# A change to a kernel

A Trainium2 kernel in Tile for eight cores. Each change is traced through the code before it is run; then its result is given, and at the end why.

## The inputs

From the reference program:

~~~python
kernel_name = 'mk_adaln_d1_jaxref_r8_401119'
_drawn_inputs = setup_float32
def setup_float32(seed: int=0):
    np.random.seed(seed)
    _w = jnp.asarray
    def _L0_attn_setup():
        import jax, jax.numpy as jnp
        import numpy as np
        B, SQ, H = (2, 256, 256)
        NH = 16
        HN = H // NH
        key = jax.random.key(0)
        ks = jax.random.split(key, 6)
        query = jax.random.normal(ks[0], (B, SQ, H), dtype=jnp.float32)
        k_in = jax.random.normal(ks[1], (B, SQ, H), dtype=jnp.float32)
        v_in = jax.random.normal(ks[2], (B, SQ, H), dtype=jnp.float32)
        Wqkv = jax.random.normal(ks[3], (3 * H, H), dtype=jnp.float32) * (1.0 / np.sqrt(H))
        Wproj = jax.random.normal(ks[4], (H, H), dtype=jnp.float32) * (1.0 / np.sqrt(H))
        bproj = jnp.zeros((H,), dtype=jnp.float32)
        return {'query': query, 'key': k_in, 'value': v_in, 'Wqkv': Wqkv, 'Wproj': Wproj, 'bproj': bproj}
    _L0_attn_in = _L0_attn_setup()
    def _L0_ffn_setup():
        import jax, jax.numpy as jnp
        import numpy as np
        TOP_K = 2
        key = jax.random.key(0)
        ks = jax.random.split(key, 4)
        G, S, F, E, H = (4, 256, 256, 8, 256)
        return {'x': jax.random.normal(ks[0], (G, S, F), dtype=jnp.float32), 'router_logits': jax.random.normal(ks[1], (F, E), dtype=jnp.float32) * 0.02, 'gating_einsum': jax.random.normal(ks[2], (E, 2, H, F), dtype=jnp.float32) * 0.02, 'linear': jax.random.normal(ks[3], (E, H, F), dtype=jnp.float32) * 0.02, 'per_expert_scale': jnp.ones((E,), dtype=jnp.float32), 'router_scale': jnp.ones((F,), dtype=jnp.float32)}
    _L0_ffn_in = _L0_ffn_setup()
    _L0_c = _w((lambda *s: np.random.randn(*s).astype(np.float32) * 0.05)(4, 256))
    _L0_wmod = _w((lambda *s: np.random.randn(*s).astype(np.float32) * 0.05)(256, 6 * 256) * 256 ** (-0.5))
    _d = {'L0_attn_query': _L0_attn_in['query'], 'L0_attn_key': _L0_attn_in['key'], 'L0_attn_value': _L0_attn_in['value'], 'L0_attn_Wqkv': _L0_attn_in['Wqkv'], 'L0_attn_Wproj': _L0_attn_in['Wproj'], 'L0_attn_bproj': _L0_attn_in['bproj'], 'L0_ffn_router_logits': _L0_ffn_in['router_logits'], 'L0_ffn_gating_einsum': _L0_ffn_in['gating_einsum'], 'L0_ffn_linear': _L0_ffn_in['linear'], 'L0_ffn_per_expert_scale': _L0_ffn_in['per_expert_scale'], 'L0_ffn_router_scale': _L0_ffn_in['router_scale'], 'L0_c': _L0_c, 'L0_wmod': _L0_wmod}
    _x0 = _d['L0_attn_query']
    _d['L0_attn_query'] = jax.random.normal(jax.random.fold_in(jax.random.key(0), 1), (4, 512, 256), dtype=_x0.dtype)
    del _x0
    return _d
def setup_float32(seed=0):
    import zlib
    import numpy as np
    out = dict(_drawn_inputs(seed))
    spreads = {'L0_attn_bproj': (0.0, 0.326),
     'L0_ffn_per_expert_scale': (1.0, 0.6),
     'L0_ffn_router_scale': (1.0, 0.6)}
    factors = {'L0_ffn_router_logits': 8.0, 'L0_ffn_gating_einsum': 8.0, 'L0_ffn_linear': 8.0}
    for name, (base, spread) in spreads.items():
        noise = np.random.default_rng([zlib.crc32(name.encode()), seed]).standard_normal(out[name].shape)
        drawn = base * np.exp(spread * noise) if base else spread * noise
        out[name] = jnp.asarray(drawn.astype(out[name].dtype))
    for name, factor in factors.items():
        out[name] = (out[name] * factor).astype(out[name].dtype)
    return out
def setup_inputs():
    return {k: jnp.asarray(v).astype(jnp.bfloat16) for k, v in setup_float32(0).items()}
~~~

## The kernel

This version passes the check below. Lines that stand in the diff are not repeated here, as marked.

~~~python
import concourse.bass as bass
import concourse.tile as tile
from concourse import mybir
from concourse.masks import make_identity
from concourse.replica_groups import get_cc_xor_peer_info
BF = mybir.dt.bfloat16
F32 = mybir.dt.float32
U32 = mybir.dt.uint32
# ... lines 9 to 14 stand in the diff
    base = arm.logical - arm.logical % 8
    total = 0
    for r in range(1, 8):
        p = get_cc_xor_peer_info(base + r, r, node_id_4=arm.node_id_4)
        total += bin(p.peer_dma_mask).count("1")
    return total
def kernel(tc, ins, outs):
    nc = tc.nc
    with (
        tc.sbuf_pool(name="sb", bufs=1) as sb,
        tc.sbuf_pool(name="wk", bufs=2) as wk,
        tc.psum_pool(name="psS", bufs=2) as psS,
        tc.psum_pool(name="psT", bufs=2) as psT,
        tc.psum_pool(name="psC", bufs=2) as psC,
        tc.manual_schedule(),
    ):
        _body(tc, nc, ins, outs, sb, wk, psS, psT, psC)
# ... lines 32 to 41 stand in the diff
    c4 = T("c4", [4, 256], BF)
    S.dma_start(out=c4[:], in_=ins["L0_c"][:, :])
    load_x(0)
    wm = T("wm", [128, 2, 1536], BF)
    wmod = ins["L0_wmod"].rearrange("(c p) n -> p c n", p=128)
    xT = T("xT", [128, 4, 2, 512], BF)
    def load_xT(b):
# ... lines 49 to 68 stand in the diff
    load_x(3)
    load_xT(3)
    SY.dma_start(out=wm[:, :, 512:1536], in_=wmod[:, :, 512:1536])
    xo = T("xo", [128, 2, 256], BF)
    SY.dma_start(
        out=xo[:],
        in_=x[bass.ds(bq, 1), bass.ds(half * 256, 256), :].rearrange("o (t p) f -> p (o t) f", p=128),
    )
    wp = T("wp", [128, 2, 256], BF)
    SY.dma_start(out=wp[:], in_=ins["L0_attn_Wproj"].rearrange("(c p) n -> p c n", p=128))
    wg = T("wg", [128, 8, 2, 512], BF)
    wl = T("wl", [128, 8, 2, 256], BF)
    ge = ins["L0_ffn_gating_einsum"].rearrange("e g h f -> e (g h) f")
    for e in range(8):
        SY.dma_start_transpose(out=wg[:, e, :, :], in_=ge[e])
    for j in range(2):
        SY.dma_start(out=wl[:, 4 * j : 4 * j + 4], in_=ins["L0_ffn_linear"][4 * j : 4 * j + 4].rearrange("e (c p) f -> p e c f", p=128))
    ident = T("ident", [128, 128], BF)
    make_identity(nc, ident[:])
    wT = T("wT", [128, 2, 384], BF)
    V.memset(wT[:], 0.0)
    cen = T("cen", [128, 2, 256], BF)
    V.memset(cen[:], -1.0 / 256)
    for c in range(2):
        V.tensor_tensor(cen[:, c, 128 * c : 128 * c + 128], ident[:], cen[:, c, 128 * c : 128 * c + 128], ALU.add)
    Vs = T("Vs", [128, 4, 4, 4, 17], BF)
    V.memset(Vs[:], 1.0)
    ones = T("ones", [128, 128], BF)
    V.memset(ones[:], 1.0)
    eps5 = T("eps5", [128, 1])
    V.memset(eps5[:], 1e-5)
    onesf = T("onesf", [128, 128])
    G.memset(onesf[:], 1.0)
    econst = T("econst", [128, 1])
    G.memset(econst[:], E_)
    mhalf = T("mhalf", [128, 4])
    G.memset(mhalf[:], -0.5)
    iota8 = T("iota8", [128, 8])
    G.iota(iota8[:], [[1, 8]], channel_multiplier=0, allow_small_or_imprecise_dtypes=True)
    bp = T("bp", [128, 2, 1], BF)
    bpb = T("bpb", [128, 256], BF)
    rl = T("rl", [128, 2, 8], BF)
    rs = T("rs", [128, 2, 1], BF)
    pes = T("pes", [128, 8], BF)
    with nc.allow_non_contiguous_dma(reason="tiny vectors"):
        G.dma_start(out=rs[:], in_=ins["L0_ffn_router_scale"].rearrange("(c p o) -> p c o", p=128, o=1))
        G.dma_start(out=rl[:], in_=ins["L0_ffn_router_logits"].rearrange("(c p) e -> p c e", p=128))
# ... lines 116 to 126 stand in the diff
    def stats(b, ts=range(4)):
        for t in ts:
            V.bn_stats(st[b][:, t, :], xs[:, b, t, :])
    def rst(b, act):
        for t in range(4):
            V.bn_aggr(mv[b][:, t, :], st[b][:, t, :])
        if act:
            S.activation(rstd[b][:, :, 0], mv[b][:, :, 1], AF.Ln, bias=eps5[:])
            S.activation(rsb[b][:], rstd[b][:, :, 0], AF.Exp, scale=-0.5)
            S.activation(rstd[b][:, :, 0], rstd[b][:, :, 0], AF.Exp, scale=-0.5)
        else:
            V.tensor_scalar(rstd[b][:, :, 0], mv[b][:, :, 1], 1e-5, None, ALU.add)
# ... lines 139 to 153 stand in the diff
        if eng is S:
            S.copy(Wb[:, b], pwb[:, :, 0:320])
# ... lines 156 to 179 stand in the diff
    pcf = pc[:].rearrange("p c k -> p (c k)")
    S.activation(ec[:], pcf, AF.Exp, scale=-1.0)
    V.tensor_scalar(ec[:], ec[:], 1e30, 1.0, ALU.min, ALU.add)
    V.reciprocal(ec[:], ec[:])
    sc = T("sc", [128, 8])
    V.tensor_tensor(sc[:], ec[:], pcf, ALU.mult)
    schl = T("schl", [128, 2, 2, 4], BF)
    scv = sc[:].rearrange("p (c k) -> p c k", c=2)
    V.tensor_copy(schl[:, :, 0, :], scv)
# ... lines 189 to 195 stand in the diff
    sa = T("modA", [128, 4, 4])
    V.tensor_copy(sa[:], pm[:, :, 4:8])
    V.tensor_tensor(sa[:], sa[:], pm[:, :, 0:4], ALU.add)
    ca1 = T("ca1", [128, 2, 4])
# ... lines 200 to 206 stand in the diff
    for j, k in enumerate((1, 0)):
        S.copy(wT[:, :, 128 * j : 128 * j + 128].rearrange("p c (i d) -> p c i d", i=4)[:, :, :, 0:16], pw[:, k].rearrange("p c (i d) -> p c i d", i=4))
    S.copy(wT[:, :, 256:384].rearrange("p c (j v) -> p c j v", j=2), pw[:, 2].unsqueeze(2).to_broadcast([128, 2, 2, 64]))
# ... lines 210 to 216 stand in the diff
        P.matmul(pqb[:, 4:8], wT[:, c, 256:384], sab[:, c, :], start=(c == 0), stop=(c == 1))
    qb = T("qb", [128, 4])
    vb = T("vb", [128, 2, 1])
    S.copy(qb[:], pqb[:, 0:4])
    for j in range(2):
        S.copy(vb[64 * j : 64 * j + 64, :, 0], pqb[64 * j : 64 * j + 64, 4:8].rearrange("p (c j) -> p c j", j=2)[:, :, j])
    qkv_q(0)
    wmodb(1, S)
    stats(1)
    rst(1, False)
    units = [(0, 0), (0, 1), (1, 0), (1, 1), (2, 0), (3, 0), (2, 1), (3, 1)]
    PTs = {}
    pctx = {}
# ... lines 230 to 237 stand in the diff
                P.matmul(
                    ps[:, h, 128 * kc : 128 * kc + 128],
                    KT[32 * i : 32 * i + 16, b, 128 * kc : 128 * kc + 128],
                    QT[32 * i : 32 * i + 16, b, 128 * qt : 128 * qt + 128],
                    start=True, stop=True,
                )
        S.activation(PTs[k][:, 2 * hp : 2 * hp + 2].rearrange("p h k q -> p h (k q)"), ps[:], AF.Exp, scale=0.25)
# ... lines 245 to 261 stand in the diff
        V.tensor_scalar(tmp, g, 0.0, 0.5, ALU.is_ge, ALU.subtract)
        V.tensor_scalar(o, g, -1.0, None, ALU.mult)
        V.tensor_tensor(o, o, g, ALU.max)
        V.scalar_tensor_tensor(o, o, 0.25, tmp, ALU.max, ALU.mult)
    modB = T("modB", [128, 8, 1])
    ga = T("ga", [128, 2, 1])
    gtmp = T("gtmp", [128, 2, 1])
    cb1 = T("cb1", [128, 2, 1])
    sbm = modB
    gab = T("gab", [128, 256])
    gbb = T("gbb", [128, 256])
    gt1 = T("gt1", [128, 256])
# ... lines 274 to 280 stand in the diff
        V.tensor_copy(modB[:], pm2[:, :, 1:2])
        V.tensor_tensor(modB[:], modB[:], pm2[:, :, 0:1], ALU.add)
        clampsign(ga[:], modB[:, 0:2, :], gtmp[:])
        G.tensor_scalar(cb1[:], modB[:, 4:6, :], 1.0, None, ALU.add)
# ... lines 285 to 291 stand in the diff
                P.matmul(pgb[:], schl[:, c, hl, bass.ds(pbq, 1)].to_broadcast([128, 128]), wm[:, c, col : col + 256], start=(n == 0), stop=(n == 3))
                n += 1
        clampsign(o, pgb[:], gt1[:])
# ... lines 295 to 301 stand in the diff
        V.tensor_tensor(WpT[:, :, 0:256], pwp[:], gab[:].unsqueeze(1).to_broadcast([128, 2, 256]), ALU.mult)
        G.tensor_tensor(bgab[:], bpb[:], gab[:], ALU.mult)
        for t in range(2):
            G.tensor_tensor(xob[:, t], bgab[:], xo[:, t], ALU.add)
    rsl = T("rsl", [128, 2, 1])
    RA = T("RA", [128, 2, 16])
    R0 = T("R0", [128, 2, 8])
    R1 = T("R1", [128, 2, 8])
    R1h = T("R1h", [128, 2, 2, 8], BF)
    R2 = T("R2", [128, 2, 8])
    R2h = T("R2h", [128, 2, 2, 8], BF)
    RB = T("RB", [128, 2, 8])
    prs = T("prs", [128, 16])
    xoT = T("xoT", [128, 2, 256], BF)
    xr = T("xr", [128, 2, 8])
    pesf = T("pesf", [128, 8])
    def prepC():
        G.tensor_scalar(rsl[:], rs[:], 1.0 / 16, None, ALU.mult)
        for c in range(2):
            G.tensor_scalar(R0[:, c], rl[:, c], rsl[:, c], None, ALU.mult)
# ... lines 322 to 328 stand in the diff
        V.scalar_tensor_tensor(R1[:], prs[:, 0:8].unsqueeze(1).to_broadcast([128, 2, 8]), -1.0 / 256, RA[:, :, 0:8], ALU.mult, ALU.add)
        G.tensor_copy(R1h[:, :, 0, :], R1[:])
        G.tensor_tensor(R1h[:, :, 1, :], R1[:], R1h[:, :, 0, :], ALU.subtract)
        for c in range(2):
            G.tensor_scalar(R2[:, c], R1[:, c], ga[:, c], None, ALU.mult)
# ... lines 334 to 346 stand in the diff
                for hl in range(2):
                    P.matmul(prw[:, c, :], wp[:, fc, 128 * c : 128 * c + 128], R2h[:, fc, hl, :], start=(n == 0), stop=(n == 3))
                    n += 1
        for t in range(2):
            for c in range(2):
                P.matmul(prw[:, 2 + t, :], onesf[:], RB[:, c], start=(c == 0), stop=False)
            n = 0
            for c in range(2):
                for hl in range(2):
                    P.matmul(prw[:, 2 + t, :], xoT[:, c, 128 * t : 128 * t + 128], R1h[:, c, hl, :], start=False, stop=(n == 3))
                    n += 1
        V.tensor_copy(WpT[:, :, 256:264], prw[:, 0:2])
        V.tensor_tensor(WpT[:, :, 264:272], prw[:, 0:2], WpT[:, :, 256:264], ALU.subtract)
        V.tensor_copy(xr[:], prw[:, 2:4])
    x2 = T("x2", [128, 2, 256])
    h2T = T("h2T", [128, 2, 2, 128], BF)
# ... lines 363 to 371 stand in the diff
        st2, mv2, ve, r2 = W1("st2", n=6), W1("mv2", n=2), W1("ve"), W1("r2")
        V.bn_stats(st2[:], x2[:, qt])
        V.bn_aggr(mv2[:], st2[:])
        V.tensor_scalar(ve[:], mv2[:, 1:2], 1e-5, None, ALU.add)
        G.tensor_tensor(r2[:], ve[:], mhalf[:, 0:1], ALU.pow)
        lg = W1("lg", n=8)
        V.tensor_tensor(lg[:], py[:, 256:264], xr[:, qt], ALU.add)
# ... lines 379 to 385 stand in the diff
            S.activation(h2T[:, qt, 0, :], pt[:, 0, :], AF.Identity, bias=sbm[:, 2], scale=cb1[:, 0])
        else:
            V.tensor_scalar(h2T[:, qt, 0, :], pt[:, 0, :], cb1[:, 0], sbm[:, 2], ALU.mult, ALU.add)
        V.tensor_scalar(h2T[:, qt, 1, :], pt[:, 1, :], cb1[:, 1], sbm[:, 3], ALU.mult, ALU.add)
        ch[qt] = (lg, r2)
    def chain_b(qt):
        lg, r2 = ch[qt]
        V.scalar_tensor_tensor(lg[:], lg[:], r2[:], prs[:, 8:16], ALU.mult, ALU.add)
        m8, i8, i8f = W1("m8", n=8), W1("i8", U32, 8), W1("i8f", n=2)
        hsq = W1("hsq", BF, 256)
# ... lines 396 to 402 stand in the diff
        ms, rr, dl, ee, w1, w2 = W1("ms"), W1("rr"), W1("dl"), W1("ee"), W1("w1"), W1("w2")
        V.tensor_scalar(ms[:], pss[:, 0:1], 1.0 / 256, 1e-6, ALU.mult, ALU.add)
        G.tensor_tensor(rr[:], ms[:], mhalf[:, 0:1], ALU.pow)
        A, B = W1("A", n=8), W1("B", n=8)
        V.scalar_tensor_tensor(A[:], iota8[:], i8f[:, 0:1], pesf[:], ALU.is_equal, ALU.mult)
        V.scalar_tensor_tensor(B[:], iota8[:], i8f[:, 1:2], pesf[:], ALU.is_equal, ALU.mult)
        ch[qt] = (m8, rr, dl, ee, w1, w2, A, B)
    def chain_c(qt):
        m8, rr, dl, ee, w1, w2, A, B = ch[qt]
        V.tensor_scalar(dl[:], m8[:, 1:2], m8[:, 0:1], rr[:], ALU.subtract, ALU.mult)
        G.tensor_tensor(ee[:], econst[:], dl[:], ALU.pow)
    def chain_d(qt):
        m8, rr, dl, ee, w1, w2, A, B = ch[qt]
        V.tensor_scalar(w1[:], ee[:], 1.0, None, ALU.add)
        V.reciprocal(w1[:], w1[:])
        V.tensor_tensor(w2[:], w1[:], ee[:], ALU.mult)
        V.tensor_scalar(A[:], A[:], w1[:], None, ALU.mult)
# ... lines 420 to 448 stand in the diff
            for c in range(2):
                k = ep * 4 + e1 * 2 + c
                P.matmul(pas[qt][:], a2[:, e1, c, :], wl[:, 2 * ep + e1, c, :], start=(k == 0), stop=(k == 15))
    def fin(qt):
        yo = W1("yo", n=256)
        V.scalar_tensor_tensor(yo[:], pas[qt][:], 2.0, gbb[:], ALU.mult, ALU.mult)
# ... lines 455 to 460 stand in the diff
            for arm in tc.SwitchCoreId([mybir.EngineType.Pool], n=128):
# ... lines 462 to 473 stand in the diff
    score(0, 0)
    score(0, 1)
    bc(1)
    score(1, 0)
    qkv_k(1)
    qkv_q(1)
    score(1, 1)
    pv(0)
    wmodb(2, V)
    stats(2)
    rst(2, False)
    score(2, 0)
    pv(1)
    bc(2)
    score(2, 1)
    qkv_k(2)
    qkv_q(2)
    wmodb(3, V)
    stats(3)
    rst(3, False)
    score(3, 0)
    prepA()
    pv(2)
    score(3, 1)
    bc(3)
    score(4, 0)
    pv(3)
    qkv_k(3)
    qkv_q(3)
    score(4, 1)
    gate_bc(gab[:], 512)
    G.tensor_scalar(gab[:], gab[:], 2.0, None, ALU.mult)
    prepB()
    score(5, 0)
    pv(4)
    prepC()
    score(5, 1)
    ctxfin(0, 0)
    prepD()
    score(6, 0)
    pv(5)
    ctxfin(0, 1)
    score(6, 1)
    chain_a(0, False)
    gate_bc(gbb[:], 1280)
    score(7, 0)
    pv(6)
    ctxfin(1, 0)
    for q in range(2):
# ... lines 523 to 529 stand in the diff
    chain_c(0)
    gate(0, 1)
    chain_a(1, True)
    chain_d(0)
    lin(0, 0)
    gate(0, 2)
    lin(0, 1)
    chain_b(1)
    gate(0, 3)
    chain_c(1)
    lin(0, 2)
    lin(0, 3)
    gate(1, 0)
    fin(0)
    chain_d(1)
    send(0)
    gate(1, 1)
    lin(1, 0)
    gate(1, 2)
    lin(1, 1)
    gate(1, 3)
    lin(1, 2)
# ... lines 552 to 554 stand in the diff
~~~

## The check

Each version is built for the chip and then run in the instruction-level simulator with its race detector on. The run must end, and the outputs must be finite and agree with the reference within bounds. A version can fail by a data race, a semaphore race, a deadlock, NaN or inf, wrong values, a read of memory that it has not written, or a refusal by the build. The simulator fills memory that was never written with NaN and refuses most reads of bytes that still belong to an earlier tile. Tile gives a tile its slot at its first write; tiles of one tag take their slots in the order in which the code first writes them, while other ready work may be reordered; a deadlock over slots is found when the kernel is built. The race detector takes semaphore waits and drains, with what follows from them, as order. Queue order serves between TensorE's matmuls and transposes, except in the row-tile case below; on another engine it does not order a compute instruction's write after an earlier compute instruction's read, whatever the distance. It also counts as data races, when nothing orders them, two engines on one PSUM bank and 32-partition quadrant, reads included; two matmuls from different row tiles of one tiling mode into one bank and quadrant; and two Pool instructions in which different Q7 cores both read or both write the same 16 partitions, the cores being counted from each operand's start partition. A wait on an engine's compute instruction covers its earlier compute instructions. Most reads of SBUF or PSUM bytes last written under another tensor's name are refused, padding included.

## Change 1, to the kernel above

~~~diff
--- before.py
+++ after.py
@@ -9,6 +9,206 @@
 ALU = mybir.AluOpType
 AF = mybir.ActivationFunctionType
 E_ = 2.718281828459045
+class _Op:
+    __slots__ = ("eng", "fn", "dur", "lat", "reads", "writes", "dma", "preds", "succs", "level", "idx", "start", "end")
+class _Plan:
+    def __init__(self):
+        self.ops, self.tags, self.of_tile = [], {}, {}
+        self.last_pe = None
+    def tile(self, pool, shape, dt, name, tag=None, bufs=2, own=False):
+        lst = self.tags.setdefault((id(pool), tag or name), [[], 0])
+        if len(lst[0]) < bufs:
+            nm = f"{tag or name}_{len(lst[0])}"
+            if tag in ("T", "C"):
+                t = pool.tile([128, 512], F32, name=nm, tag=nm, bufs=1)
+            else:
+                t = pool.tile(shape, dt, name=nm, tag=nm, bufs=1)
+            lst[0].append(t)
+        t = lst[0][lst[1] % bufs]
+        lst[1] += 1
+        if tag not in ("T", "C"):
+            return t
+        n = 1
+        for d in shape[1:]:
+            n *= d
+        v = t[:, 0:n] if dt == F32 else t[:, 0 : (n + 1) // 2].bitcast(dt)
+        v = v[:, 0:n]
+        if len(shape) == 3:
+            v = v.rearrange("p (a b) -> p a b", a=shape[1])
+        elif len(shape) == 4:
+            v = v.rearrange("p (a b c) -> p a b c", a=shape[1], b=shape[2])
+        return v
+    @staticmethod
+    def region(a):
+        dims = list(a.ap)
+        pstride, pn = dims[0]
+        if not isinstance(a.offset, int):
+            return (a.name, 0, 128, 0, 1 << 30)
+        p0 = a.offset // pstride if pstride else 0
+        f0 = a.offset - p0 * pstride
+        span = sum(s * (n - 1) for s, n in dims[1:]) + 1
+        esz = 4 if a.dtype in (F32, U32) else 2
+        return (a.name, p0, p0 + pn, f0 * esz, (f0 + span) * esz)
+    @staticmethod
+    def hit(x, y):
+        return x[0] == y[0] and x[1] < y[2] and y[1] < x[2] and x[3] < y[4] and y[3] < x[4]
+    def add(self, eng, fn, dur, lat, reads, writes, dma=None):
+        o = _Op()
+        o.eng, o.fn, o.dur, o.lat, o.dma = eng, fn, dur, lat, dma
+        o.reads, o.writes = reads, writes
+        o.preds, o.succs, o.idx = {}, [], len(self.ops)
+        self.ops.append(o)
+        return o
+    def engine(self, nc_eng, name):
+        plan = self
+        class E:
+            def __getattr__(self, m):
+                def call(*a, **k):
+                    plan.record(nc_eng, name, m, a, k)
+                return call
+        return E()
+    def record(self, nc_eng, eng, m, a, k):
+        aps = [v for v in list(a) + list(k.values()) if hasattr(v, "ap") and hasattr(v, "offset")]
+        out = k["out"] if "out" in k else a[0]
+        ins_ = [v for v in aps if v is not out]
+        onchip = [v for v in ins_ if str(v.space).find("DRAM") < 0]
+        writes = [self.region(out)] if str(out.space).find("DRAM") < 0 else []
+        reads = [self.region(v) for v in onchip]
+        if m == "matmul" and not k.get("start", True):
+            reads += writes
+        n = 1
+        for d in out.shape[1:]:
+            n *= d
+        psum = any("PS" in str(v.space).upper() for v in aps)
+        f32 = any(v.dtype in (F32, U32) for v in aps if v.shape[1:] and v.shape[-1] > 1)
+        nptr = sum(1 for v in ins_ if v.free_size() == 1)
+        dma = None
+        if "dma" in m:
+            size = n * out.shape[0] * 2
+            dma = max(size / 345e3, 0.02) if "transpose" not in m else size / 292e3
+            dur, lat = 0.45, 0.9
+            if eng == "Pool":
+                dur = 0.6
+        elif eng == "PE":
+            cols = n
+            kk = ins_[0].shape[0]
+            dur = max(cols / 2.0e3, 0.03)
+            if kk <= 32 and m == "matmul":
+                dur *= 0.5
+            if ins_[0].dtype == F32:
+                dur *= 4
+            lat = 0.26
+        elif eng == "ACT":
+            dur, lat = (61 + n if psum else 112 + n) / 1.2e3 + 0.09 * nptr, 0.28
+            if m == "preload_act_table_set":
+                dur = 1.283
+        elif eng == "DVE":
+            if m == "reciprocal":
+                cyc = 62 + 6.2 * n
+            elif psum or f32 or "scalar_tensor" in m or m.startswith("bn"):
+                cyc = 64 + n
+            elif m in ("tensor_scalar", "tensor_copy", "memset"):
+                cyc = 66 + n / 4
+            else:
+                cyc = 66 + n / 2
+            if m == "bn_stats":
+                cyc = 66 + ins_[0].free_size()
+            dur, lat = cyc / 960 + 0.04 * nptr, 0.2
+        else:
+            if k.get("op", a[-1] if a else None) == ALU.pow:
+                dur = 0.37 + 0.137 * n
+            elif m == "memset":
+                dur = n / 1180
+            elif m == "tensor_scalar":
+                dur = 0.1 + n * 0.0028 + 0.09 * nptr
+            else:
+                dur = 0.12 + n * 0.0021
+            lat = 0.2
+        fn = lambda: getattr(nc_eng, m)(*a, **k)
+        if m == "matmul":
+            if not k.get("start", True) and self.last_pe is not None and self.ops[-1] is self.last_pe and self.last_pe.writes == writes:
+                q, f0 = self.last_pe, self.last_pe.fn
+                q.fn = lambda: (f0(), fn())
+                q.dur += dur
+                q.reads += reads
+                return
+        o = self.add(eng, fn, dur, lat, reads, writes, dma)
+        if eng == "PE":
+            self.last_pe = o
+    def build(self):
+        last_w, touched = {}, {}
+        for o in self.ops:
+            names = {r[0] for r in o.reads + o.writes}
+            for nme in names:
+                info = self.of_tile.get(nme)
+                if info and nme not in touched:
+                    lst, j, bufs = info
+                    if j >= bufs:
+                        for q in touched.get(lst[j - bufs], []):
+                            o.preds[q.idx] = min(o.preds.get(q.idx, 9), q.lat)
+            for kind, regs in (("r", o.reads), ("w", o.writes)):
+                for r in regs:
+                    for q in touched.get(r[0], []):
+                        if q is o:
+                            continue
+                        raw = any(self.hit(r, w) for w in q.writes)
+                        war = kind == "w" and any(self.hit(r, w) for w in q.reads)
+                        if raw or war:
+                            o.preds[q.idx] = max(o.preds.get(q.idx, 0), q.lat if raw else 0.08)
+            for nme in names:
+                touched.setdefault(nme, []).append(o)
+        for o in self.ops:
+            for i, l in list(o.preds.items()):
+                q = self.ops[i]
+                if q.eng == o.eng and q.dma is None:
+                    o.preds[i] = 0.0 if o.eng == "PE" else min(l, 0.09)
+                q.succs.append(o)
+        for o in reversed(self.ops):
+            o.level = o.dur + (o.dma or 0) + max((o_s.level + o_s.preds[o.idx] for o_s in o.succs), default=0.0)
+    def issue(self, strict=()):
+        self.build()
+        free, dma_free = {}, 0.0
+        todo = list(self.ops)
+        npred = {o.idx: len(o.preds) for o in todo}
+        ready = [o for o in todo if not npred[o.idx]]
+        est = {o.idx: 0.0 for o in ready}
+        ptr = {e: [o for o in todo if o.eng == e] for e in strict}
+        order = []
+        while ready:
+            best = None
+            engs = {}
+            for o in ready:
+                if o.eng in ptr and ptr[o.eng][0] is not o:
+                    continue
+                engs.setdefault(o.eng, []).append(o)
+            for e, lst in engs.items():
+                f = free.get(e, 0.0)
+                t = max(f, min(est[o.idx] for o in lst))
+                cand = max((o for o in lst if est[o.idx] <= t + 0.03), key=lambda o: (o.level, -o.idx))
+                s = max(f, est[cand.idx])
+                if best is None or s < best[0]:
+                    best = (s, cand)
+            s, o = best
+            ready.remove(o)
+            if o.eng in ptr:
+                ptr[o.eng].pop(0)
+            o.start = s
+            free[o.eng] = s + o.dur
+            o.end = s + o.dur
+            if o.dma is not None:
+                b = max(o.end + 0.65, dma_free)
+                dma_free = b + o.dma
+                o.end = dma_free
+            order.append(o)
+            for q in o.succs:
+                est[q.idx] = max(est.get(q.idx, 0.0), o.end + q.preds[o.idx])
+                npred[q.idx] -= 1
+                if not npred[q.idx]:
+                    ready.append(q)
+        assert len(order) == len(self.ops)
+        for o in order:
+            o.fn()
+        return order
 def input_shard_spec():
     return {}
 def _peer_total(arm):
@@ -32,10 +232,15 @@
 def _body(tc, nc, ins, outs, sb, wk, psS, psT, psC):
     out = outs[0]
     x = ins["L0_attn_query"]
-    V, S, P, G, SY = nc.vector, nc.scalar, nc.tensor, nc.gpsimd, nc.sync
+    plan = _Plan()
+    V, S, P, G, SY = (plan.engine(e, n) for e, n in ((nc.vector, "DVE"), (nc.scalar, "ACT"), (nc.tensor, "PE"), (nc.gpsimd, "Pool"), (nc.sync, "SP")))
+    nc.scalar.preload_act_table_set("natural_log_exp_and_others")
+    apid = nc.scalar.partition_id()
+    pid = nc.sync.partition_id()
+    ppid = nc.tensor.partition_id()
+    vpid = nc.vector.partition_id()
     def T(name, shape, dt=F32):
         return sb.tile(shape, dt, name=name)
-    S.preload_act_table_set("natural_log_exp_and_others")
     xs = T("xs", [128, 4, 4, 256], BF)
     def load_x(b):
         SY.dma_start(out=xs[:, b], in_=x[b].rearrange("(t p) f -> p t f", p=128))
@@ -49,20 +254,16 @@
         SY.dma_start_transpose(out=xT[:, b], in_=x[b])
     wq = T("wq", [64, 3, 256], BF)
     wqv = ins["L0_attn_Wqkv"].rearrange("(i b c d) f -> b i d c f", i=4, b=4, c=3, d=16)
-    apid = S.partition_id()
     for i in range(4):
         S.dma_start(out=wq[16 * i : 16 * i + 16], in_=wqv[bass.ds(apid // 2, 1), i].rearrange("o d c f -> (o d) c f"))
     SY.dma_start(out=wm[:, :, 0:512], in_=wmod[:, :, 0:512])
     load_xT(0)
     load_x(1)
     load_xT(1)
-    pid = SY.partition_id()
     bq = pid // 2
     half = pid % 2
-    ppid = P.partition_id()
     poff = (ppid % 2) * 256
     pbq = ppid // 2
-    vpid = V.partition_id()
     voff = (vpid % 2) * 256
     load_x(2)
     load_xT(2)
@@ -116,11 +317,11 @@
         G.dma_start(out=bp[:], in_=ins["L0_attn_bproj"].rearrange("(c p o) -> p c o", p=128, o=1))
         G.dma_start(out=bpb[:], in_=ins["L0_attn_bproj"][:].partition_broadcast(128))
         G.dma_start(out=pes[:], in_=ins["L0_ffn_per_expert_scale"][:].partition_broadcast(128))
-    st = [wk.tile([128, 4, 6], F32, name="st", bufs=4) for _ in range(4)]
-    mv = [wk.tile([128, 4, 2], F32, name="mv", bufs=4) for _ in range(4)]
-    rstd = [wk.tile([128, 4, 1], F32, name="rstd", bufs=4) for _ in range(4)]
-    rsb = [wk.tile([128, 4], BF, name="rsb", bufs=4) for _ in range(4)]
-    rbc = [wk.tile([128, 512], BF, name="rbc", bufs=4) for _ in range(4)]
+    st = [plan.tile(wk, [128, 4, 6], F32, "st", bufs=4, own=True) for _ in range(4)]
+    mv = [plan.tile(wk, [128, 4, 2], F32, "mv", bufs=4, own=True) for _ in range(4)]
+    rstd = [plan.tile(wk, [128, 4, 1], F32, "rstd", bufs=4, own=True) for _ in range(4)]
+    rsb = [plan.tile(wk, [128, 4], BF, "rsb", bufs=4, own=True) for _ in range(4)]
+    rbc = [plan.tile(wk, [128, 512], BF, "rbc", bufs=4, own=True) for _ in range(4)]
     Wb = T("Wb", [128, 4, 2, 320], BF)
     KT = T("KT", [128, 4, 512], BF)
     QT = T("QT", [128, 4, 256], BF)
@@ -139,15 +340,15 @@
             G.tensor_tensor(rstd[b][:, :, 0], rstd[b][:, :, 0], mhalf[:], ALU.pow)
             G.tensor_copy(rsb[b][:], rstd[b][:, :, 0])
     def bc(b):
-        pb = psT.tile([128, 512], BF, name="prb", tag="T")
+        pb = plan.tile(psT, [128, 512], BF, "prb", "T")
         for t in range(4):
             P.transpose(pb[:, 128 * t : 128 * t + 128], rsb[b][:, t : t + 1].to_broadcast([128, 128]), ident[:])
         V.tensor_copy(rbc[b][:], pb[:])
     def wmodb(b, eng):
-        cab = wk.tile([128, 2, 256], BF, name="cab")
+        cab = plan.tile(wk, [128, 2, 256], BF, "cab")
         for c in range(2):
             V.tensor_scalar(cab[:, c], cen[:, c], ca1[:, c, b : b + 1], None, ALU.mult)
-        pwb = psS.tile([128, 2, 512], F32, name="pwb", tag="S")
+        pwb = plan.tile(psS, [128, 2, 512], F32, "pwb", "S")
         for m in range(2):
             for c in range(2):
                 P.matmul(pwb[:, m, 0:320], cab[:, c, 128 * m : 128 * m + 128], wT[:, c, 0:320], start=(c == 0), stop=(c == 1))
@@ -156,24 +357,24 @@
         else:
             V.tensor_copy(Wb[:, b], pwb[:, :, 0:320])
     def qkv_k(b):
-        pk = psT.tile([128, 512], F32, name="pk", tag="T")
+        pk = plan.tile(psT, [128, 512], F32, "pk", "T")
         for c in range(2):
             P.matmul(pk[:], Wb[:, b, c, 0:128], xT[:, b, c, :], start=(c == 0), stop=(c == 1))
         V.tensor_tensor(KT[:, b, :], pk[:], rbc[b][:], ALU.mult)
     def qkv_q(b):
-        pq = psT.tile([128, 512], F32, name="pq", tag="T")
+        pq = plan.tile(psT, [128, 512], F32, "pq", "T")
         for c in range(2):
             P.matmul(pq[:, 0:256], Wb[:, b, c, 128:256], xT[:, b, c, bass.ds(poff, 256)], start=(c == 0), stop=(c == 1))
         for t in range(4):
             for c in range(2):
                 P.matmul(pq[:, 256 + 64 * t : 320 + 64 * t], xT[:, b, c, 128 * t : 128 * t + 128], Wb[:, b, c, 256:320], start=(c == 0), stop=(c == 1))
-        q0 = wk.tile([128, 256], BF, name="q0")
+        q0 = plan.tile(wk, [128, 256], BF, "q0")
         V.tensor_tensor(q0[:], pq[:, 0:256], rbc[b][:, bass.ds(voff, 256)], ALU.mult)
         V.tensor_scalar(QT[:, b, :], q0[:], qb[:, b : b + 1], None, ALU.add)
         V.tensor_tensor(Vs[:, b, :, :, 0:16].rearrange("p t i d -> p t i d"), pq[:, 256:512].rearrange("p (t i d) -> p t i d", t=4, i=4),
                         rstd[b][:].unsqueeze(3).to_broadcast([128, 4, 4, 16]), ALU.mult)
     stats(0, [0, 1])
-    pc = psT.tile([128, 2, 4], BF, name="pc", tag="T")
+    pc = plan.tile(psT, [128, 2, 4], BF, "pc", "T")
     for c in range(2):
         P.transpose(pc[:, c, :], c4[:, 128 * c : 128 * c + 128], ident[0:4, 0:4])
     ec = T("ec", [128, 8])
@@ -189,7 +390,7 @@
     V.tensor_tensor(schl[:, :, 1, :], scv, schl[:, :, 0, :], ALU.subtract)
     stats(0, [2, 3])
     rst(0, True)
-    pm = psT.tile([128, 4, 8], F32, name="pm", tag="T")
+    pm = plan.tile(psT, [128, 4, 8], F32, "pm", "T")
     for j in range(4):
         for c in range(2):
             P.matmul(pm[:, j, :], wm[:, c, 128 * j : 128 * j + 128], schl[:, c].rearrange("p h k -> p (h k)"), start=(c == 0), stop=(c == 1))
@@ -200,7 +401,7 @@
     V.tensor_scalar(ca1[:], sa[:, 2:4, :], 1.0, None, ALU.add)
     sab = T("sab", [128, 2, 4], BF)
     G.tensor_copy(sab[:], sa[:, 0:2, :])
-    pw = psC.tile([128, 3, 2, 64], BF, name="pw", tag="C")
+    pw = plan.tile(psC, [128, 3, 2, 64], BF, "pw", "C")
     for k in range(3):
         for c in range(2):
             P.transpose(pw[:, k, c, :], wq[:, k, 128 * c : 128 * c + 128], ident[0:64, 0:64])
@@ -210,7 +411,7 @@
     wmodb(0, S)
     bc(0)
     qkv_k(0)
-    pqb = psC.tile([128, 8], F32, name="pqb", tag="C")
+    pqb = plan.tile(psC, [128, 8], F32, "pqb", "C")
     for c in range(2):
         P.matmul(pqb[:, 0:4], wT[:, c, 128:256], sab[:, c, :], start=(c == 0), stop=(c == 1))
     for c in range(2):
@@ -230,8 +431,8 @@
     def score(k, hp):
         b, qt = units[k]
         if hp == 0:
-            PTs[k] = wk.tile([128, 4, 4, 128], BF, name="PT", bufs=3)
-        ps = psS.tile([128, 2, 512], F32, name="ps", tag="S")
+            PTs[k] = plan.tile(wk, [128, 4, 4, 128], BF, "PT", bufs=3, own=True)
+        ps = plan.tile(psS, [128, 2, 512], F32, "ps", "S")
         for kc in range(4):
             for h in range(2):
                 i = 2 * hp + h
@@ -245,17 +446,17 @@
     def pv(k):
         b, qt = units[k]
         if qt not in pctx:
-            pctx[qt] = psC.tile([128, 16, 17], F32, name="pctx", tag="C")
+            pctx[qt] = plan.tile(psC, [128, 16, 17], F32, "pctx", "C")
         for i in range(4):
             for kc in range(4):
                 P.matmul(pctx[qt][:, 4 * b + i, :], PTs[k][:, i, kc, :], Vs[:, b, kc, i, :], start=(kc == 0), stop=(kc == 3), skip_group_check=True)
     ctxT = T("ctxT", [128, 2, 2, 128], BF)
     def ctxfin(qt, c):
-        rc = wk.tile([128, 8, 1], F32, name="rc")
-        cx = wk.tile([128, 8, 16], BF, name="cx")
+        rc = plan.tile(wk, [128, 8, 1], F32, "rc")
+        cx = plan.tile(wk, [128, 8, 16], BF, "cx")
         V.reciprocal(rc[:], pctx[qt][:, 8 * c : 8 * c + 8, 16:17])
         V.tensor_tensor(cx[:], pctx[qt][:, 8 * c : 8 * c + 8, 0:16], rc[:].to_broadcast([128, 8, 16]), ALU.mult)
-        pct = psT.tile([128, 128], BF, name="pct", tag="T")
+        pct = plan.tile(psT, [128, 128], BF, "pct", "T")
         P.transpose(pct[:], cx[:].rearrange("p n d -> p (n d)"), ident[:])
         V.tensor_scalar(ctxT[:, qt, c, :], pct[:], vb[:, c], None, ALU.add)
     def clampsign(o, g, tmp):
@@ -274,7 +475,7 @@
     bga = T("bga", [128, 2, 1])
     xob = T("xob", [128, 2, 256])
     def prepA():
-        pm2 = psT.tile([128, 8, 2], F32, name="pm2", tag="T")
+        pm2 = plan.tile(psT, [128, 8, 2], F32, "pm2", "T")
         for j in range(8):
             for c in range(2):
                 P.matmul(pm2[:, j, :], wm[:, c, 512 + 128 * j : 640 + 128 * j], schl[:, c, :, bass.ds(pbq, 1)].rearrange("p h k -> p (h k)"), start=(c == 0), stop=(c == 1))
@@ -285,7 +486,7 @@
         G.tensor_scalar(ga[:], ga[:], 2.0, None, ALU.mult)
         G.tensor_tensor(bga[:], bp[:], ga[:], ALU.mult)
     def gate_bc(o, col):
-        pgb = psT.tile([128, 256], F32, name="pgb", tag="T")
+        pgb = plan.tile(psT, [128, 256], F32, "pgb", "T")
         n = 0
         for c in range(2):
             for hl in range(2):
@@ -295,7 +496,7 @@
     WpT = T("WpT", [128, 2, 272], BF)
     bgab = T("bgab", [128, 256])
     def prepB():
-        pwp = psT.tile([128, 2, 256], BF, name="pwp", tag="T")
+        pwp = plan.tile(psT, [128, 2, 256], BF, "pwp", "T")
         for c in range(2):
             for fc in range(2):
                 P.transpose(pwp[:, c, 128 * fc : 128 * fc + 128], wp[:, fc, 128 * c : 128 * c + 128], ident[:])
@@ -322,7 +523,7 @@
             G.tensor_scalar(RA[:, c, 0:8], R0[:, c], cb1[:, c], None, ALU.mult)
             G.tensor_scalar(RA[:, c, 8:16], R0[:, c], sbm[:, 2 + c], None, ALU.mult)
         G.tensor_copy(pesf[:], pes[:])
-        pr = psT.tile([128, 16], F32, name="pr", tag="T")
+        pr = plan.tile(psT, [128, 16], F32, "pr", "T")
         for c in range(2):
             P.matmul(pr[:], onesf[:], RA[:, c], start=(c == 0), stop=(c == 1))
         V.tensor_copy(prs[:], pr[:])
@@ -334,13 +535,13 @@
             G.tensor_scalar(RB[:, c], R1[:, c], bga[:, c], None, ALU.mult)
         G.tensor_copy(R2h[:, :, 0, :], R2[:])
         G.tensor_tensor(R2h[:, :, 1, :], R2[:], R2h[:, :, 0, :], ALU.subtract)
-        pxo = psT.tile([128, 2, 256], BF, name="pxo", tag="T")
+        pxo = plan.tile(psT, [128, 2, 256], BF, "pxo", "T")
         for t in range(2):
             for c in range(2):
                 P.transpose(pxo[:, c, 128 * t : 128 * t + 128], xo[:, t, 128 * c : 128 * c + 128], ident[:])
         V.tensor_copy(xoT[:], pxo[:])
     def prepD():
-        prw = psT.tile([128, 4, 8], F32, name="prw", tag="T")
+        prw = plan.tile(psT, [128, 4, 8], F32, "prw", "T")
         for c in range(2):
             n = 0
             for fc in range(2):
@@ -363,9 +564,9 @@
     wbc = T("wbc", [128, 2, 8, 128], BF)
     ch = {}
     def W1(name, dt=F32, n=1):
-        return wk.tile([128, n], dt, name=name)
+        return plan.tile(wk, [128, n], dt, name)
     def chain_a(qt, act):
-        py = psT.tile([128, 272], F32, name="py", tag="T")
+        py = plan.tile(psT, [128, 272], F32, "py", "T")
         for c in range(2):
             P.matmul(py[:], ctxT[:, qt, c, :], WpT[:, c, :], start=(c == 0), stop=(c == 1))
         V.tensor_tensor(x2[:, qt], py[:, 0:256], xob[:, qt], ALU.add)
@@ -379,7 +580,7 @@
         V.tensor_tensor(lg[:], lg[:], py[:, 264:272], ALU.add)
         xn2 = W1("xn2", BF, 256)
         V.tensor_scalar(xn2[:], x2[:, qt], mv2[:, 0:1], r2[:], ALU.subtract, ALU.mult)
-        pt = psT.tile([128, 2, 128], BF, name="pt2", tag="T")
+        pt = plan.tile(psT, [128, 2, 128], BF, "pt2", "T")
         for c in range(2):
             P.transpose(pt[:, c, :], xn2[:, 128 * c : 128 * c + 128], ident[:])
         if act:
@@ -396,7 +597,7 @@
         V.tensor_tensor(hsq[:], h2T[:, qt].rearrange("p c q -> p (c q)"), h2T[:, qt].rearrange("p c q -> p (c q)"), ALU.mult)
         V.max(m8[:], lg[:])
         V.max_index(i8[:], m8[:], lg[:])
-        pss = psT.tile([128, 2], F32, name="pss", tag="T")
+        pss = plan.tile(psT, [128, 2], F32, "pss", "T")
         for c in range(2):
             P.matmul(pss[:], hsq[:, 128 * c : 128 * c + 128], ones[:, 0:2], start=(c == 0), stop=(c == 1))
         V.tensor_copy(i8f[:], i8[:, 0:2])
@@ -420,29 +621,30 @@
         wt = W1("wt", BF, 8)
         V.scalar_tensor_tensor(wt[:], B[:], w2[:], A[:], ALU.mult, ALU.add)
         for g in range(2):
-            pb = psT.tile([128, 4, 128], F32, name="pb", tag="T")
+            pb = plan.tile(psT, [128, 4, 128], F32, "pb", "T")
             for e in range(4):
                 P.matmul(pb[:, e, :], wt[:, 4 * g + e : 4 * g + e + 1].to_broadcast([128, 128]), ident[:], start=True, stop=True)
             S.copy(wbc[:, qt, 4 * g : 4 * g + 4, :], pb[:])
     mine = [T(f"mine{q}", [128, 256], BF) for q in range(2)]
     pas, gls, a1s, a2s, pgs = {}, {}, {}, {}, {}
     def gate(qt, ep):
-        pg = psS.tile([128, 2, 512], F32, name="pg", tag="S")
+        pg = plan.tile(psS, [128, 2, 512], F32, "pg", "S")
         for e1 in range(2):
             e = 2 * ep + e1
             for m in range(4):
                 for c in range(2):
                     P.matmul(pg[:, e1, 128 * m : 128 * m + 128], wg[:, e, c, 128 * m : 128 * m + 128], h2T[:, qt, c, :], start=(c == 0), stop=(c == 1))
-        gl = wk.tile([128, 2, 256], BF, name="gl", bufs=4)
+        gl = plan.tile(wk, [128, 2, 256], BF, "gl", bufs=4, own=True)
         S.activation(gl[:], pg[:, :, 0:256], AF.Gelu_apprx_tanh)
-        a1 = wk.tile([128, 2, 2, 128], BF, name="a1", bufs=4)
+        plan.ops[-1].reads.append(("table", 0, 1, 0, 1))
+        a1 = plan.tile(wk, [128, 2, 2, 128], BF, "a1", bufs=4, own=True)
         V.tensor_tensor(a1[:].rearrange("p e c q -> p e (c q)"), gl[:], pg[:, :, 256:512], ALU.mult)
         a1s[qt, ep] = a1
     def lin(qt, ep):
         if ep == 0:
-            pas[qt] = psC.tile([128, 256], F32, name="pa", tag="C")
+            pas[qt] = plan.tile(psC, [128, 256], F32, "pa", "C")
         a1 = a1s[qt, ep]
-        a2 = wk.tile([128, 2, 2, 128], BF, name="a2", bufs=4)
+        a2 = plan.tile(wk, [128, 2, 2, 128], BF, "a2", bufs=4, own=True)
         for e1 in range(2):
             V.tensor_tensor(a2[:, e1], a1[:, e1], wbc[:, qt, 2 * ep + e1 : 2 * ep + e1 + 1, :].to_broadcast([128, 2, 128]), ALU.mult)
         for e1 in range(2):
@@ -455,6 +657,8 @@
         V.tensor_tensor(mine[qt][:], yo[:], x2[:, qt], ALU.add)
     every = [T(f"every{q}", [128, 8, 256], BF) for q in range(2)]
     def send(qt):
+        plan.add("Pool", lambda: send_now(qt), 1.5, 5.0, [plan.region(mine[qt][:]), plan.region(every[qt][:])], [])
+    def send_now(qt):
         ev = every[qt]
         with tc.collective(replica_groups=[list(range(8))], shared_outs=[ev[:]], sems=1, stream=f"s{qt}") as cc:
             (recv,) = cc.sems
@@ -462,12 +666,12 @@
                 rank = arm.logical % 8
                 if rank == 0:
                     cc.wait_entry_barrier(synchronizes=[ev[:]])
-                    G.tensor_copy(ev[:, 0, :], mine[qt][:])
+                    nc.gpsimd.tensor_copy(ev[:, 0, :], mine[qt][:])
                     cc.wait_inc(recv, _peer_total(arm), acquire=[ev[:]])
                 else:
                     p = get_cc_xor_peer_info(arm.logical, rank, node_id_4=arm.node_id_4)
                     cc.remote_dma(ev[:, rank, :], mine[qt][:], remote_sem=recv, pid=p.peer_pid, routing_id=p.peer_routing_id, dma_engine_mask=p.peer_dma_mask)
-        SY.dma_start(
+        nc.sync.dma_start(
             out=out.rearrange("b (s t p) f -> t p (b s) f", p=128, t=2)[qt],
             in_=ev[:],
         )
@@ -523,7 +727,8 @@
         G.memset(every[q][:], 0.0)
     score(7, 1)
     chain_b(0)
-    S.preload_act_table_set("gelu_apprx_tanh_and_others")
+    exps = [plan.region(t[:]) for t in PTs.values()]
+    plan.add("ACT", lambda: nc.scalar.preload_act_table_set("gelu_apprx_tanh_and_others"), 1.283, 0.0, exps, [("table", 0, 1, 0, 1)])
     gate(0, 0)
     pv(7)
     ctxfin(1, 1)
@@ -552,3 +757,4 @@
     lin(1, 3)
     fin(1)
     send(1)
+    plan.issue(strict=("SP",))
~~~

### Trace

1. The diff, hunk by hunk.
 - New `_Op` and `_Plan`: tile rotation, byte regions, a recorder, a dependency builder and a list scheduler.
 - `_body`: V, S, P, G and SY become recorders. The first table preload and the four `partition_id()` calls go straight to `nc` at the top.
 - `st`, `mv`, `rstd`, `rsb`, `rbc`, `PT`, `gl`, `a1`, `a2`, `W1` and all PSUM tiles go through `plan.tile`.
 - `gate`: the gelu also reads a pseudo-region "table".
 - `send` is deferred through `send_now`, which uses `nc.gpsimd` and `nc.sync` directly.
 - The gelu preload becomes an op that reads the PT regions and writes "table".
 - `plan.issue(strict=("SP",))` ends the body.

2. Storage. psS asks for S_0 and S_1, each [128,2,512] F32, two banks: four banks. psT makes T_0 and T_1, psC makes C_0 and C_1, one 2 KiB bank each: four more. The sum is 8 of 8. In `wk` each name still has 2, 3 or 4 buffers, so SBUF does not grow. Every tag holds one tile, allocated once with `bufs=1`, so no tile waits for another's release. A slot deadlock has nothing to form on. T and C users are now views of one tensor, so a read of bytes under another name does not arise from slot reuse.

3. Views. `pc` has shape [128,2,4] in BF: n = 8, `t[:, 0:4].bitcast(dt)` gives 8 elements, regrouped with a=2. `pctx` has n = 272 F32, 1088 bytes. `pw` has n = 384 BF, 768 bytes. `pk` has n = 512 F32, 2048 bytes. All lie inside one bank.

4. Does reordering lose synchronisation? Ops reach `nc` in the planned order, and Tile derives its waits from that order, bank-level waits included. A dependency missed by the plan would therefore, row tiles and the sends apart, give stale or unwritten data rather than a race. The question becomes whether `build` finds every true dependency.

5. `record` collects every argument with `ap` and `offset`, keywords included, so bias, scale and scalar pointers count as reads. A register offset makes the region cover the whole tensor, so `rbc[b][:, bass.ds(voff, 256)]` is safe. One gap: `ins_ = [v for v in aps if v is not out]` drops an input that is the same object as the output. In `clampsign`, `V.tensor_tensor(o, o, g, ALU.max)` loses its read of `o`. Its write of the same bytes is recorded, and `build` tests `self.hit(r, w) for w in q.writes` for writes too, so the order before and after holds through that write.

6. `make_identity(nc, ident[:])` and the first preload bypass the plan. They run while the body is traced, hence before all planned ops, and `ident` is not written again. Its readers need no plan edge.

7. Accumulation. A `start` matmul clears the bits of the whole bank in its quadrants, as the Trainium skill's PSUM page states, so a foreign `start` inside an open group would lose a sum. `record` fuses a `start=False` matmul when `self.ops[-1] is self.last_pe` and the writes are equal. `pm` j=0: c=0 makes an op and c=1 fuses. `prw[:, 2 + t, :]`: six matmuls, two with `onesf` and four with `xoT`, fuse into one. `pgb`: four fuse. Each is issued whole.

8. The exception is `lin`: vector multiplies stand between its calls, so `pas[qt]` is four ops over k = 0..3, 4..7, 8..11 and 12..15. C rotation: pw C_0, pqb C_1, pctx[0] C_0, pctx[1] C_1, pas[0] C_0, pas[1] C_1. Can a `pv` start clear C_0 between the ops? `pas` writes bytes 0..1024. `ctxfin(0,0)` reads within 0..544 and `ctxfin(0,1)` within 544..1088, so the first `pas` op follows both, and those reads follow all four `pv` ops of qt 0. The same holds in C_1 for qt 1. The later `lin` ops chain on equal writes.

9. Views of one slot that do not overlap: `pctx` columns for b=3 start at byte 816, past `pw`'s 768, so the plan has no edge between them. Each writes its own bytes, and `pw`'s transposes do not accumulate. In S, a score's kc=3 columns (bytes 1536..2048) may even precede an older `pwb` (0..1280). The `pwb` start clears bits, not data, and the score group is a single finished matmul. Tile serialises the copy of `pwb` against PE in that bank.

10. Row tiles: score writes bank h from row 32*(2*hp+h). Two scores on one slot are separated by the first's Exp over `ps[:]`, which hits all its columns. PE waits on ACT there, so queue order is not needed. `pwb` uses the full 128 rows, another tiling mode.

11. Tables: at the preload `PTs` has units 0..7 over three buffers. Its reads hit every Exp write of PT, so it follows all score Exps, and the earlier Ln and Exp feed those scores. Each gelu reads "table", which follows. Later ACT work is Copy and Identity, fillers in every set.

12. Send: reads of `mine[qt]` and `every[qt]` place it after `fin` and the memset of `every`. The schedule depends only on traced costs, so all eight cores issue alike. SP outputs enter at send time. A load queued behind output 0 would serve only qt 1 and form no cycle, because send 0 needs nothing from it.

13. Scheduler: edges always go from a lower index to a higher one, and SP order is recorded order, so some candidate always exists. The two `wm` DMAs overlap in region span (the c stride), which adds an edge in SP order.

14. `with nc.allow_non_contiguous_dma(...)` now surrounds recording; the five Pool DMAs are issued later, outside it. Would the builder refuse them? The innermost dims: `rs` and `bp` have o=1, `rl` e of 8 contiguous, `bpb` and `pes` contiguous rows. None has a last step above 1. How the builder treats a one-element last dim is not printed, and the Trainium skill does not say. This stays a risk of refusal, not a finding.

15. Weighing: data edges, open groups, row tiles, tables and the sends all close. The riskiest access is the split `pas` accumulation in the reused C banks, closed by the write hits in `build`. What remains is the late DMA issue outside its context and the AP attributes the recorder relies on. The forecast is a pass.

Verdict before the run: it passes the check (chance of passing: 76 in 100).

### Result

The version passed the check.

## Why change 1 passed

A near version deadlocked:

~~~text
concourse.bass_interp.DeadlockException: Deadlock detected!
Tile prb_238 (needed by I-487, InstMatmult from kernel.py::112) is waiting for a slot of tag 'T' of pool 'psT' (bufs=2); all of that tag's slots are held by pm_175, prb_225.
If the tiles on a line above must be live at the same time, raise bufs= for their tag or give some of them another tag.
Core 0, ins I-488, InstMatmult from kernel.py::112 deadlocked waiting for instruction I-487, InstMatmult from kernel.py::112 to start in instruction I-488
Core 0, ins I-490, InstMatmult from kernel.py::112 deadlocked waiting for instruction I-488, InstMatmult from kernel.py::112 to start in instruction I-490
[cut]
~~~

From that version to this one:

~~~diff
--- before.py
+++ after.py
@@ -15,13 +15,28 @@
     def __init__(self):
         self.ops, self.tags, self.of_tile = [], {}, {}
+        self.last_pe = None
     def tile(self, pool, shape, dt, name, tag=None, bufs=2, own=False):
-        kw = {"tag": tag} if tag else {}
-        if own:
-            kw["bufs"] = bufs
-        t = pool.tile(shape, dt, name=name, **kw)
-        lst = self.tags.setdefault((id(pool), tag or name), [])
-        lst.append(t[:].name)
-        self.of_tile[t[:].name] = (lst, len(lst) - 1, bufs)
-        return t
+        lst = self.tags.setdefault((id(pool), tag or name), [[], 0])
+        if len(lst[0]) < bufs:
+            nm = f"{tag or name}_{len(lst[0])}"
+            if tag in ("T", "C"):
+                t = pool.tile([128, 512], F32, name=nm, tag=nm, bufs=1)
+            else:
+                t = pool.tile(shape, dt, name=nm, tag=nm, bufs=1)
+            lst[0].append(t)
+        t = lst[0][lst[1] % bufs]
+        lst[1] += 1
+        if tag not in ("T", "C"):
+            return t
+        n = 1
+        for d in shape[1:]:
+            n *= d
+        v = t[:, 0:n] if dt == F32 else t[:, 0 : (n + 1) // 2].bitcast(dt)
+        v = v[:, 0:n]
+        if len(shape) == 3:
+            v = v.rearrange("p (a b) -> p a b", a=shape[1])
+        elif len(shape) == 4:
+            v = v.rearrange("p (a b c) -> p a b c", a=shape[1], b=shape[2])
+        return v
     @staticmethod
     def region(a):
@@ -110,5 +125,15 @@
                 dur = 0.12 + n * 0.0021
             lat = 0.2
-        self.add(eng, lambda: getattr(nc_eng, m)(*a, **k), dur, lat, reads, writes, dma)
+        fn = lambda: getattr(nc_eng, m)(*a, **k)
+        if m == "matmul":
+            if not k.get("start", True) and self.last_pe is not None and self.ops[-1] is self.last_pe and self.last_pe.writes == writes:
+                q, f0 = self.last_pe, self.last_pe.fn
+                q.fn = lambda: (f0(), fn())
+                q.dur += dur
+                q.reads += reads
+                return
+        o = self.add(eng, fn, dur, lat, reads, writes, dma)
+        if eng == "PE":
+            self.last_pe = o
     def build(self):
         last_w, touched = {}, {}
~~~

The place most likely to break is slot rotation under a reordered issue. In the near version every logical tile was its own `pool.tile(shape, dt, name=name, **kw)`, so Tile gave slots in the order in which the plan wrote them. The plan's model of this was the `of_tile` edges, which `build` adds only at a tile's first touch.

The message shows them insufficient there: `prb_238` needed a slot of tag `T`, `bufs=2`, while `pm_175` and `prb_225` held both, and I-488 and I-490 queued behind I-487. Such an edge binds one op alone: writes to other columns of the same tile, such as three of the four transposes in `bc`, carry none. The plan could thus put a third T tile's first write ahead of what frees a held one, and the message reports that state; it does not name the missing release.

In this version `if len(lst[0]) < bufs:` allocates each tag's tiles once, under their own tags with `bufs=1`, and `t = lst[0][lst[1] % bufs]` reuses them. No tile then waits for another's slot. The fusing of `start=False` matmuls in the same diff allocates no tile and frees none. Two users of one tile share a name, so `build` orders them where `hit` finds overlapping bytes, and Tile derives its waits from the order issued.

The rule, from the message and the code: when a tag's slots are all held, the next tile's first write needs one of them freed, and what frees it must not itself wait behind that write. The build found the deadlock, so nothing reached a chip.

The trace in hindsight. Step 2 decided it: one allocation per tag leaves no slot to wait for.

Step 8 is false in "all four `pv` ops of qt 0": there are four `pv` calls for qt 0, each running 4 × 4 = 16 matmuls, which `record` fuses into four ops. The order it claims still holds.

Step 9 is false for bank 0 in "may even precede an older `pwb` (0..1280)". The copy reads `pwb[:, :, 0:320]`, and `region` takes its span: (512 + 320) × 4, so bytes 0..3328. That covers h=0 at 1536..2048; only h=1, at 3584..4096, escapes.

Step 11 is false for one Exp in "the earlier Ln and Exp feed those scores": the last activation of `rst(0, True)` writes `rstd[0]`, which feeds `Vs` and so `pv(0)`, not a score. It still precedes the preload, because unit 3's Exp writes the PT buffer that `pv(0)` reads.

Step 14 left the builder's view of the late Pool DMAs open; the pass settles that it accepts them.

To carry over. When a planner reorders a Tile kernel's instructions, check whether pool tiles are still allocated per logical use. If each tag is allocated once and reused as views, check instead that the planner's byte-overlap test orders successive users.
